# A change to a kernel

A Trainium2 kernel in raw Bass. Each change is traced through the code before it is run; then its result is given, and at the end why.

## The inputs

The reference program's inputs, by name, type and shape:

~~~text
x: float32 [2, 512, 256]
ctx_1024: float32 [2, 1024, 256]
mask_BxS2_if0: int32 [2, 1024]
g_xattn: float32 [4]
g_ffn: float32 [4]
L0_xattn_Wk: float32 [256, 256]
L0_xattn_bk: float32 [256]
L0_xattn_Wv: float32 [256, 256]
L0_xattn_bv: float32 [256]
L0_xattn_Wq: float32 [256, 256]
L0_xattn_bq: float32 [256]
L0_xattn_Woff: float32 [80, 256]
L0_xattn_boff: float32 [80]
L0_xattn_Wo: float32 [256, 256]
L0_xattn_bo: float32 [256]
L0_ffn_rhs: float32 [256, 256]
L1_xattn_Wq: float32 [16, 256, 8]
L1_xattn_Wk: float32 [16, 256, 8]
L1_xattn_Wv: float32 [16, 256, 8]
L1_xattn_Wo: float32 [128, 256]
L1_ffn_Wg: float32 [256, 8]
L1_ffn_bg: float32 [8]
L1_ffn_W1: float32 [8, 256, 1024]
L1_ffn_W2: float32 [8, 1024, 256]
L2_xattn_Wq: float32 [256, 256]
L2_xattn_bq: float32 [256]
L2_xattn_Wk: float32 [256, 256]
L2_xattn_bk: float32 [256]
L2_xattn_Wv: float32 [256, 256]
L2_xattn_bv: float32 [256]
L2_xattn_Wo: float32 [256, 256]
L2_xattn_bo: float32 [256]
L2_ffn_w1_w: float32 [1024, 256]
L2_ffn_w1_s: float32 [1024]
L2_ffn_w2_w: float32 [1024, 256]
L2_ffn_w2_s: float32 [1024]
L2_ffn_h1_w: float32 [1024, 1024]
L2_ffn_h1_s: float32 [1024]
L2_ffn_h2_w: float32 [1024, 1024]
L2_ffn_h2_s: float32 [1024]
L2_ffn_w3_w: float32 [256, 1024]
L2_ffn_w3_s: float32 [256]
L3_xattn_Wq: float32 [256, 32]
L3_xattn_bq: float32 [32]
L3_xattn_Wk: float32 [256, 32]
L3_xattn_bk: float32 [32]
L3_xattn_Wv: float32 [256, 32]
L3_xattn_bv: float32 [32]
L3_xattn_Wo: float32 [32, 256]
L3_xattn_bo: float32 [256]
L3_ffn_W_r: float32 [256, 256]
L3_ffn_W_k: float32 [256, 256]
L3_ffn_W_v: float32 [256, 256]
L3_ffn_mu_r: float32 [256]
L3_ffn_mu_k: float32 [256]
~~~

## The kernel

This version passes the check below. Parts that the changes do not touch are left out, as marked.

~~~python
from contextlib import ExitStack
import concourse.bass as bass
from concourse import mybir
F32 = mybir.dt.float32
BF16 = mybir.dt.bfloat16
F32R = mybir.dt.float32r
I32 = mybir.dt.int32
ALU = mybir.AluOpType
ACT = mybir.ActivationFunctionType
AX = mybir.AxisListType
P = 128
D = 256
DC = D // P
B = 2
S = 512
M = 1024
T = B * S
NT = T // P
QT = S // P
CT = B * M
NCT = CT // P
CH = 512
EPS_LN = 1e-5
MAGIC = 1.5 * 2.0**23
H0, HD0, NK = 16, 16, 5
HK = H0 * NK
LEFT = (-NK) // 2
WIN = 8
NWIN = 3
BACK = 5
ROWS = M + S + 8
ATT = {1: (16, 8, 256 ** -0.5), 2: (16, 16, 0.25), 3: (8, 4, 1.0 / float(32.0 ** 0.5))}
HG = 2
KT = M // P
PARTS = 2
PROD = 3
HALF_P = P // HG
SHIFT_ROWS = 2
SQ = 32
KQ_BUFS = 4
PROBS = 6
NGROUPS = {l: B * ATT[l][0] // HG for l in ATT}
GROUP0 = {l: sum(NGROUPS[i] for i in range(1, l)) for l in range(1, 5)}
EW = {l: ATT[l][0] * ATT[l][1] for l in ATT}
EC = {l: max(1, EW[l] // P) for l in ATT}
PREP0 = {l: sum(EC[i] * CT // CH for i in range(1, l)) for l in range(1, 5)}
QCH0 = {l: sum(EC[i] * T // CH for i in range(1, l)) for l in range(1, 5)}
GEN_STEPS = M // WIN - 1
GEN_LINKS = 10
def keys_and_queries(gi):
    return 16 * 2 * HG * (gi // KQ_BUFS + 1)
def cleared(l, g):
    return GROUP0[l] + l + g + 1
def contexts_read(l, g):
    return (GROUP0[l] + g) // 2 + 1 - (l - 1)
def chunk_rows(k):
    return chunk_of(k)[1]
def chunk_of(k):
    l = next(l for l in ATT if k < PREP0[l + 1])
    j = k - PREP0[l]
    return l, min(P, EW[l]), j // (CT // CH), j % (CT // CH)
LN_AT = {0: 0, 2: 1, 3: 2, 4: 3, 5: 4, 6: 5, 7: 6}
OUT_AT = {0: 0, 1: 1, 2: 2, 4: 3, 5: 4, 6: 5}
CTX_BANKS0 = {0: 0, 1: 2 * DC, 2: 2 * DC + 2 * EC[1], 3: 2 * DC + 2 * EC[1] + 2 * EC[2]}
HALVES = HG * QT * 2
# ... lines 66 to 72 stand in the diff
WEIGHT_SLOTS = (2, 6)
LN_HOLDS = {3: 8, 4: 60, 5: 22, 6: 12, 7: 16}
QUERY_HOLDS = {1: 16, 2: 20, 3: 22}
CTX_HOLD, UNIT_HOLD, MIX_HOLD = 14, 44, 22
COPY_SLOT = 1
CLEAR_SLOT = 1
CTX_SLOT = 4
XN0 = {s: s * NT for s in range(8)}
LATE_LOADS = 2 + 3 * 2 + 2 * 3
STORE_LAG = 3
PBUFS = 4
KCHUNKS = PREP0[4]
PREP_BANKS = (2, 3, 4, 5)
VW = sum(EW.values())
V0 = {l: sum(EW[i] for i in range(1, l)) for l in ATT}
RESTS = [0] * 6 + [1] * 3 + [2] * 6 + [1]
assert sum(RESTS) == KCHUNKS
KV_EARLY = (0, 1, 2, KT - 1)
LN0_BANKS = ((0, 1), (6, 7))
QT0_BANKS = ((6, 7), (0, 1))
FLAG_AT = QT
OUT0_BANKS = (6, 4)
TOKENS_AT_MAX, QUERY_AT_MAX, SPLIT_AT_MAX = 3, 7, 10
QT_BANKS = (0, 1, 6, 7)
KV_FIRST = QT + 2
KV_SEQ = [b * KT + i for b in range(B) for i in (0, KT - 1, *range(1, QT + 1))] + [b * KT + i for b in range(B) for i in range(QT + 1, KT - 1)]
assert KCHUNKS == 2 * NT == NCT
def schedule(l):
    steps, turns, u, total = [], 0, 0, NGROUPS[l] * HALVES
    batch = NGROUPS[l] // B
    finish = {}
    for b in range(B - 1):
        first = NGROUPS[l] * KT - LEAD // HG + 1
        assert first > (b + 1) * batch * KT + CTX_SLOT
        for i, step in enumerate([("heads", (b, c)) for c in range(EC[l])] + [("out", (b, i)) for i in range(2)]):
            finish[first + i] = step
        last = first + EC[l] + 2
        finish[last] = ("variance", b)
        finish[last + NORMAL_LAG] = ("normalise", b)
    def turn(kind, *what):
        nonlocal turns
        steps.append((kind, *what, turns))
        turns += 1
    def maxima(upto):
        nonlocal u
        while u < min(upto, total):
            turn("max", u)
            u += 1
            if l == 1 and u in (TOKENS_AT_MAX, QUERY_AT_MAX, SPLIT_AT_MAX):
# ... lines 122 to 128 stand in the diff
        steps.append(("normal", *steps[-1][1:]))
    for g in range(NGROUPS[l]):
        for kt in range(KT):
            sl = g * KT + kt
            maxima(LEAD + HG * sl - sl % 2)
            if u == total and LEAD + HG * (sl - 1) >= total and sl not in finish:
                for _ in range(TAIL_HOLDS):
                    turn("hold")
            steps.append(("score", g, kt))
            maxima(LEAD + HG * sl)
            if sl % 2 and sl >= VALUES_LAG:
                steps.append(("values", (sl - VALUES_LAG) // KT, (sl - VALUES_LAG) % KT // 2))
            if kt == COPY_SLOT and g:
                steps.append(("copy", g - 1))
            if kt == CTX_SLOT and g and g % 2 == 0:
                context(g - 1)
            if sl in finish and finish[sl][0] in ("heads", "out"):
                turn(*finish[sl])
            elif sl in finish:
                steps.append(finish[sl])
    steps += [("values", NGROUPS[l] - 1, m) for m in range((KT - VALUES_LAG + 1) // 2, KT // 2)] + [("copy", NGROUPS[l] - 1)]
    context(NGROUPS[l] - 1)
    steps.append(("tokens", 0))
    for c in range(EC[l]):
        turn("heads", (B - 1, c))
    for i in range(2):
        turn("out", (B - 1, i))
    return steps
E_MOE, F_MOE = 8, 1024
FM = F_MOE // P
CAP = 176
SUB = CAP // 2
OVER = (T - 1) // CAP
SLOT_ROWS = -(-(E_MOE + OVER) * CAP // P) * P
UP_PER_BANK = CH // CAP
MOE_BUFS = 3
F_GLU = 1024
NF = F_GLU // P
GC = F_GLU
UP_FS = GC // (2 * DC * P)
UP_CHUNKS = NF // UP_FS
W3_CHUNKS = NF * D // GC
GLU_HALF = list(range(UP_CHUNKS + 2 * NF))
W3_FIRST = len(GLU_HALF)
GLU_ORDER = GLU_HALF[:-NF] + [W3_FIRST + i for i in range(W3_CHUNKS)] + GLU_HALF[-NF:] + GLU_HALF
GLU_RAW = 3
TOKENS_AT = NF // 2
GLU_CHUNKS = W3_FIRST + W3_CHUNKS
SCAN_EACH = -(-GLU_CHUNKS // E_MOE)
BF16_REST = 0xFFFF
BLOCKS = 3 * NF
def raw_loads(n):
    return len(range(n % GLU_RAW, GLU_CHUNKS, GLU_RAW)) + n // GLU_RAW + 1
def glu_half(n):
    return int(n >= len(GLU_HALF) + W3_CHUNKS)
def glu_blocks(n):
    c = GLU_ORDER[n]
    return glu_half(n) * BLOCKS + ((c + 1) * UP_FS if c < UP_CHUNKS else NF + c + 1 - UP_CHUNKS)
def glu_buffer(n):
    return sum(c < W3_FIRST for c in GLU_ORDER[:n]) % 2
def build(nc, io):
    with ExitStack() as ctx:
        def sb(name, shape, dt=F32):
            return ctx.enter_context(nc.sbuf_tensor(name, shape, dt))
        def sem(name):
            return ctx.enter_context(nc.semaphore(name))
        st_bank = [ctx.enter_context(nc.psum_tensor(f"st_bank{i}", [P, 2, CH], F32)) for i in range(2)]
        bank = [st_bank[i // 2][:, i % 2, :] for i in range(4)]
        bank += [ctx.enter_context(nc.psum_tensor(f"bank{i}", [P, CH], F32))[:, :] for i in range(4, 8)]
        kv_table = nc.dram_tensor("kv_table", [B, ROWS, 2 * D], F32).ap()
        kparts = {l: nc.dram_tensor(f"kparts{l}", [ATT[l][0] * ATT[l][1], PROD, CT], F32).ap() for l in ATT}
        qparts = {l: nc.dram_tensor(f"qparts{l}", [ATT[l][0] * ATT[l][1], PROD, T], F32).ap() for l in ATT}
        slot_in = nc.dram_tensor("slot_in", [SLOT_ROWS, D], F32).ap()
        slot_out = nc.dram_tensor("slot_out", [SLOT_ROWS, D], F32).ap()
        x = sb("x", [P, NT, D])
        xn = sb("xn", [P, NT, D])
        xnT = sb("xnT", [P, DC, T])
        with nc.sbuf_tensor("ctxT", [P, DC, CT], F32) as ctxT:
            pass
        g_x = [sb(f"g_x{i}", [P, DC, T], F32R) for i in range(2)]
# ... lines 209 to 211 left out
        identb = sb("identb", [P, P], BF16)
# ... lines 213 to 215 left out
        before = sb("before", [P, P], BF16)
# ... lines 217 to 232 left out
        class Region:
            def __init__(self, at=0):
                self.at = at
            def take(self, shape, dt=F32):
# ... lines 237 to 240 left out
                ap = arena[:, self.at:self.at + words]
                self.at += words
                assert self.at <= ARENA, self.at
# ... lines 244 to 284 left out
        qp_mm, qp_hi, qp_lo = sem("qp_mm"), sem("qp_hi"), sem("qp_lo")
# ... lines 286 to 290 left out
        st_mm, exp_ready, pv_mm, pv_done = sem("st_mm"), sem("exp_ready"), sem("pv_mm"), sem("pv_done")
# ... lines 292 to 321 left out
        w0kv_at = r.at
        a_w0kv = r.take([DC, 2 * D])
        a_bkv = r.take([2 * D])
        w0q_at = r.at
# ... lines 326 to 330 left out
        kv0_at = r.at
# ... lines 332 to 343 left out
        end_l0 = r.at
# ... lines 345 to 352 left out
        assert r3.at <= w0q_at
# ... lines 354 to 374 left out
        after_att = r.at
# ... lines 376 to 389 left out
        sums = [r.take([2 * E_MOE]) for _ in range(4)]
# ... lines 391 to 398 left out
        assert r.at <= after_att
        r = Region(GLU_WORDS)
        assert r.at >= after_att
# ... lines 402 to 417 left out
        assert r.at <= kv0_at + 4 * 2 * D
        i8xq, i8xT = r.take([NT, D], BF16), r.take([DC, T], BF16)
        i8xr, i8xsc, i8sc_bc = r.take([NT]), r.take([NT]), r.take([D])
        assert r.at <= kv0_at + 4 * 2 * D + NT * D
# ... lines 422 to 436 left out
        def bc(ap, shape):
            return ap.to_broadcast(shape)
# ... lines 439 to 460 left out
        def _(sp):
# ... lines 462 to 544 left out
            def load_rows(l, g, dst, src, cols):
                H, dh, _ = ATT[l]
                gi, h0 = GROUP0[l] + g, (g % (H // HG)) * HG
                for i in range(HG):
                    head = src[(h0 + i) * dh:(h0 + i + 1) * dh, :, cols].rearrange("d c t -> (d c) t")
                    at = i * HALF_P + SHIFT_ROWS
                    sp.dma_start(dst[at:at + PROD * dh].bitcast(F32), head).then_inc(kq_ld[gi % KQ_BUFS], 16)
# ... lines 552 to 558 left out
            def queries_load(l, g):
# ... lines 560 to 564 left out
                k = QCH0[l] + g % (ATT[l][0] // HG) * HG * ATT[l][1] // P * 2 + b
                sp.wait_ge(qp_st[k % 2], 16 * PARTS * (k // 2 + 1))
                load_rows(l, g, Qc[gi % KQ_BUFS], qparts[l], slice(b * S, (b + 1) * S))
            def shift_load(l, g):
                gi = GROUP0[l] + g
                sp.wait_ge(max_lo, gi + 1)
                for i in range(SHIFT_ROWS):
                    sp.dma_start(Qc[gi % KQ_BUFS][i:i + HALF_P + 1:HALF_P].bitcast(F32).rearrange("h (q n) -> h q n", q=QT),
# ... lines 573 to 637 left out
            for slots in (slot_in, slot_out):
                sp.dma_start(slots.rearrange("(p a) d -> p (a d)", p=P).rearrange("p (k d) -> p k d", d=D // 2),
                             bc(zero_row[:].unsqueeze(1), [P, SLOT_ROWS // P * 2, D // 2])).then_inc(slots_zeroed, 16)
# ... lines 641 to 651 left out
        def _(pool):
# ... lines 653 to 656 left out
            pool.tensor_copy(identb[:], ident[:]).then_inc(consts_ready, 1)
# ... lines 658 to 677 left out
            for n in range(2 * NT):
# ... lines 679 to 682 left out
                if n < NT:
                    pool.wait_ge(q0_ready, t // 2 + 1)
                    pool.tensor_tensor(a_prod[n % 2], a_win[n % NWIN], bc(a_q0[:, t, :].unsqueeze(1), [P, WIN, D]), ALU.mult).then_inc(prod_ready, 1)
                else:
                    pool.wait_ge(attw_ready, t + 1)
                    pool.tensor_tensor(by_row(a_prod[n % 2]).rearrange("p (h d) j -> p j h d", h=H0), a_win[n % NWIN].rearrange("p j (h d) -> p j h d", h=H0),
                                       bc(a_A[t % 3].rearrange("p h j -> p j h").unsqueeze(3), [P, WIN, H0, HD0]), ALU.mult).then_inc(prod_ready, 1)
            def shift_rows(l, g, shifts, contexts):
# ... lines 691 to 695 left out
                for h in range(HG):
                    ins = pool.memset(Qc[gi % KQ_BUFS][h * HALF_P:h * HALF_P + SHIFT_ROWS].bitcast(F32), 0.0)
# ... lines 698 to 701 left out
            def attention(l):
# ... lines 703 to 709 left out
                for step in schedule(l):
# ... lines 711 to 722 left out
                    elif step[0] == "normal" and step[1] < NGROUPS[l] - 1:
# ... lines 724 to 730 left out
                        ch.link(pool.tensor_tensor(rsum_p, sums[:, :, :, dh], bc(minus_one[:, 0:1].unsqueeze(2), [P, QT, 2 * HG]), ALU.pow))
                        pool.tensor_tensor(dst, sums[:, :, :, 0:dh], bc(rsum_p.unsqueeze(3), [P, QT, 2 * HG, dh]), ALU.mult).then_inc(norm_ready, 1)
# ... lines 733 to 762 left out
        def _(act):
# ... lines 764 to 874 left out
            for g in range(KQ_BUFS):
                if g:
                    act.activation(Kc[g], bc(onesf[:, 0:1], [P, M]), ACT.Copy, scale=-1.0)
                act.activation(Qc[g], bc(zero_row[:, 0:1], [P, CH]), ACT.Copy).then_inc(kq_clear, 1)
# ... lines 879 to 890 left out
            def q_store(l, k, i):
                n, j = min(P, EW[l]), k - QCH0[l]
                c, q = j // 2, j % 2
                act.wait_ge(qp_lo if i else qp_hi, k + 1)
                rows, copies = qparts[l][c * P:c * P + n, :, q * CH:(q + 1) * CH], 1 if i else PARTS
                act.dma_start(rows[:, PARTS:] if i else rows[:, 0:PARTS],
                              bc(qph[k % 2][i][0:n].bitcast(F32).unsqueeze(1), [n, copies, CH])).then_inc(qp_st[k % 2], 16)
            def query_part(l, j):
                n, k = min(P, EW[l]), QCH0[l] + j
# ... lines 900 to 908 left out
            def attention(l):
                H, dh, scale = ATT[l]
                n = min(P, EW[l])
                if l > 1:
                    for j in range(QCH0[l + 1] - QCH0[l]):
                        query_part(l, j)
                        if j >= 1:
                            q_store(l, QCH0[l] + j - 1, 1)
                    q_store(l, QCH0[l + 1] - 1, 1)
# ... lines 918 to 1016 left out
        def _(pe):
            def hold_clock(n, b):
                for _ in range(n):
                    pe.matmul(bank[b], identb[:], bc(identb[:].unsqueeze(1), [P, CH // P, P]), start=True, stop=True)
# ... lines 1021 to 1123 left out
            def out0_bias(b):
                for i in range(QT // 2):
                    pe.matmul(bank[OUT0_BANKS[b] + i], onesf[0:1, :], bc(bo0[:].unsqueeze(1), [1, 2, D]), start=True, stop=False)
# ... lines 1127 to 1133 left out
            for c in range(DC):
                for i in range(DC):
                    ins = pe.transpose(bank[c][:, 0:D // 2].bitcast(BF16)[:, i * P:(i + 1) * P], i8wq[:, i, c * P:(c + 1) * P], identb[:])
# ... lines 1137 to 1139 left out
            for i in range(DC):
                ins = pe.matmul(bank[OUT0_BANKS[0]][:, i * P:(i + 1) * P], bc(i8wsc[:, i:i + 1], [P, P]), ident[:], start=True, stop=True)
            ins.then_inc(i8_bc, 1)
            def i8_transposes(b):
                pe.wait_ge(i8_qT, DC)
                for t in range(b * QT, (b + 1) * QT):
                    pe.wait_ge(i8_xq, t + 1)
                    for c in range(DC):
                        ins = pe.transpose(bank[b * DC + c][:, 0:CH // 2].bitcast(BF16)[:, (t % QT) * P:(t % QT + 1) * P], i8xq[:, t, c * P:(c + 1) * P], identb[:])
# ... lines 1149 to 1157 left out
                        ins.then_inc(out_mm, 2)
            i8_transposes(0)
            i8_products(0)
            def ln_transposes(stage, batches=range(B)):
                transposes(xn, xnT_mm, 0, D, xn_ready, XN0[stage], batches)
            def query_product(l, j):
                n, k = min(P, EW[l]), QCH0[l] + j
                c, q = j // 2, j % 2
                pe.wait_ge(xnT_ready, LN_AT[2 * l] * 4 + (2 if j == 0 else 4))
                for i in range(DC):
                    ins = pe.matmul(bank[j][0:n, :], w[l]["q"][:, i, c * P:c * P + n], xnT[:, i, q * CH:(q + 1) * CH], start=(i == 0), stop=(i == DC - 1))
                ins.then_inc(qp_mm, 1)
            def attention(l):
                H, dh, _ = ATT[l]
                n = min(P, EW[l])
                stage = 2 * l
                if l > 1:
                    for j in range(QCH0[l + 1] - QCH0[l]):
                        query_product(l, j)
                    hold_clock(QUERY_HOLDS[l], 4)
                else:
                    hold_clock(QUERY_HOLDS[l], 1)
                    pe.wait_ge(x_ready, stage * NT)
                order = schedule(l)
                rotation = [step for step in order if step[0] in ("max", "context", "heads", "out", "hold")]
                def bank_read(place):
                    step = rotation[place - len(TURN_BANKS)]
                    kind, what = step[0], step[1]
                    if kind == "hold":
                        return max_fin, GROUP0[l] + 1
                    if kind == "max":
                        return max_red, GROUP0[l] * HALVES + what + 1
                    if kind == "heads":
                        return ctxT_ready, CTX_BANKS0[l] + what[0] * EC[l] + what[1] + 1
                    if kind == "out":
                        return x_ready, stage * NT + what[0] * QT + what[1] * 2 + 2
                    if what < NGROUPS[l] - 1:
                        return ctx_read, contexts_read(l, what)
                    return norm_ready, (GROUP0[l] + what) // 2 + 1
                def row_max(u, place):
                    g, hh, qt, half = u // HALVES, u % HG, u // (2 * HG) % QT, u // HG % 2
                    gi, rows = GROUP0[l] + g, slice(hh * HALF_P, (hh + 1) * HALF_P)
                    if u % HALVES == 0:
                        pe.wait_ge(kq_clear, cleared(l, g))
                        pe.wait_ge(kq_ld[gi % KQ_BUFS], keys_and_queries(gi))
                    if place >= len(TURN_BANKS):
                        pe.wait_ge(*bank_read(place))
                    pe.matmul(bank[TURN_BANKS[place % 3]], Qc[gi % KQ_BUFS][rows, qt * P:(qt + 1) * P], Kc[gi % KQ_BUFS][rows, half * CH:(half + 1) * CH],
                              start=True, stop=True).then_inc(max_mm, 1)
                def hold_bank(place):
                    pe.wait_ge(*bank_read(place))
                    rows = slice(place % 3 % HG * HALF_P, (place % 3 % HG + 1) * HALF_P)
                    pe.matmul(bank[TURN_BANKS[place % 3]], identb[rows], bc(identb[rows].unsqueeze(1), [HALF_P, CH // P, P]), start=True, stop=True)
                def score(g, kt):
                    gi = GROUP0[l] + g
                    sl = gi * KT + kt
                    if sl == GROUP0[l] * KT:
                        pe.wait_ge(qp_lo, QCH0[l + 1])
                    if kt == 0:
                        pe.wait_ge(shift_ld[gi % KQ_BUFS], 16 * SHIFT_ROWS * (gi // KQ_BUFS + 1))
                    if sl >= 2:
                        pe.wait_ge(exp_ready, sl - 1)
                    for hh in range(HG):
                        rows = slice(hh * HALF_P, (hh + 1) * HALF_P)
                        ins = pe.matmul(st_bank[sl % 2][:, hh, :], Kc[gi % KQ_BUFS][rows, kt * P:(kt + 1) * P], Qc[gi % KQ_BUFS][rows, :], start=True, stop=True)
                    ins.then_inc(st_mm, 1)
                def values(g, m):
                    gi = GROUP0[l] + g
                    b, h0 = g // (H // HG), (g % (H // HG)) * HG
                    sl = gi * KT + 2 * m
                    pe.wait_ge(exp_ready, sl + 2)
                    if m == 0:
                        pe.wait_ge(pv_evac, gi) if g else pe.wait_ge(pv_done, l)
                    for i in range(2):
                        for hh in range(HG):
                            tiles = prob[(sl + i) % PROBS][:, hh, :].rearrange("p (j a q) -> p a j q", a=2, q=P)
                            for a in range(2):
                                at = (a * HG + hh) * 32
                                ins = pe.matmul(bank[7][at:at + dh + 1, 0:D], vaug[l][:, b * KT + 2 * m + i, h0 + hh, :], tiles[:, a],
                                                start=(m == 0 and i == 0), stop=(m == KT // 2 - 1 and i == 1))
# ... lines 1238 to 1245 stand in the diff
                    pe.wait_ge(*bank_read(place))
                    turned = bank[TURN_BANKS[place % 3]].rearrange("p (t r e) -> p t r e", t=QT, r=2)
                    for i in range(2):
                        for j in range(QT // 2):
                            ins = pe.transpose(turned[:, 2 * j:2 * j + 2, i, :], pvs[i][:, j * P:(j + 1) * P], ident[:])
                    ins.then_inc(pv_tr, 1)
                def turn_heads(which, place):
                    b, c = which
                    pe.wait_ge(norm_ready, (GROUP0[l] + (b + 1) * NGROUPS[l] // B) // 2)
                    pe.wait_ge(*bank_read(place))
                    for q in range(QT):
                        ins = pe.transpose(bank[TURN_BANKS[place % 3]][0:n, q * P:(q + 1) * P], xn[:, b * QT + q, c * P:c * P + n], ident[:])
                    ins.then_inc(ctxT_mm, 1)
                def output(which, place):
                    b, i = which
                    pe.wait_ge(ctxT_ready, CTX_BANKS0[l] + (b + 1) * EC[l])
                    pe.wait_ge(*bank_read(place))
                    for j in range(2):
                        t = b * QT + 2 * i + j
                        o = bank[TURN_BANKS[place % 3]][:, j * D:(j + 1) * D]
                        for c in range(EC[l]):
                            ins = pe.matmul(o, xnT[0:n, c, t * P:(t + 1) * P], w[l]["o"][:, c, :], start=(c == 0), stop=(c == EC[l] - 1 and l == 1))
                        if l > 1:
                            ins = pe.matmul(o, onesf[0:1, :], w[l]["bo"][:], start=False, stop=True)
                        ins.then_inc(out_mm, 1)
                if l == 1:
                    pe.wait_ge(prepv_evac, NCT)
                for step in order:
                    if step[0] == "max":
                        row_max(*step[1:])
                    elif step[0] == "hold":
                        hold_bank(*step[1:])
                    elif step[0] == "warm":
                        warm()
                    elif step[0] == "score":
                        score(*step[1:])
                    elif step[0] == "values":
                        values(*step[1:])
                    elif step[0] == "context":
                        turn_context(*step[1:])
                    elif step[0] == "tokens":
                        ln_transposes(2 * l + 1, [step[1]])
                    elif step[0] == "late tokens":
                        ln_transposes(2, [1])
                    elif step[0] == "late query":
                        query_product(1, 1)
                    elif step[0] == "heads":
                        turn_heads(*step[1:])
                    elif step[0] == "out":
                        output(*step[1:])
            ln_transposes(2, [0])
            query_product(1, 0)
            i8_transposes(1)
            i8_products(1)
            attention(1)
            hold_clock(LN_HOLDS[3], 2)
            ln_transposes(3, [1])
            pe.wait_ge(xnT_ready, (LN_AT[3] + 1) * 4)
            pe.wait_ge(moe_small, 32)
            for t in range(NT):
                o = bank[6][:, t * E_MOE:(t + 1) * E_MOE]
                for i in range(DC):
                    ins = pe.matmul(o, xnT[:, i, t * P:(t + 1) * P], wg[:, i, :], start=(i == 0), stop=(i == DC - 1))
            ins.then_inc(lg_mm, 1)
            for l in (2, 3):
                o = bank[5][0:1, (l - 2) * D:(l - 1) * D]
                for c in range(EC[l]):
                    pe.matmul(o, w[l]["bv"][:, c:c + 1], w[l]["o"][:, c, :], start=(c == 0), stop=False)
                ins = pe.matmul(o, onesf[0:1, 0:1], w[l]["bo"][:], start=False, stop=True)
            ins.then_inc(prepv_mm, 1)
            pe.wait_ge(onehot_ready, 1)
            pe.wait_ge(consts_ready, 6)
            hots = onehot_b.rearrange("p t e -> p (t e)")
            pe.matmul(bank[7][:, 0:NT * E_MOE], before[:], hots, start=True, stop=False)
            for k in range(1, NT):
                pe.matmul(bank[7][:, k * E_MOE:NT * E_MOE], onesb[:], hots[:, 0:(NT - k) * E_MOE], start=False, stop=(k == NT - 1))
            pe.matmul(bank[4][:, 0:NT * E_MOE], onesb[:], hots, start=True, stop=True).then_inc(rank_mm, 1)
            pe.wait_ge(mask_ready, 1)
            pe.wait_ge(prepv_evac, NCT + 1)
            pe.matmul(bank[5][:, 0:NT * E_MOE], onesf[:], mskd.rearrange("p t e -> p (t e)"), start=True, stop=True).then_inc(den_mm, 1)
# ... lines 1326 to 1396 left out
            def gated_unit(low_weights):
                def split_products(out, weights, tokens, weights_stay, first, last):
                    pairs = [(0, 0), (0, 1)] + [(1, 0)] * low_weights
                    for i, (a, b) in enumerate(pairs):
# ... lines 1401 to 1403 left out
                for n, c in enumerate(GLU_ORDER):
# ... lines 1405 to 1409 left out
                    if c < UP_CHUNKS:
                        pe.wait_ge(tokens_split, (h + 1) * DC)
                        for i in range(UP_FS):
# ... lines 1413 to 1416 left out
                            for j in range(2):
                                for k in range(DC):
                                    at = (j * DC + k) * UP_FS * P + i * P
                                    ins = split_products(bank[2 * j + f % 2], [v[:, at:at + P] for v in wbuf], [v[:, k, h * CH:(h + 1) * CH] for v in g_x], True,
# ... lines 1421 to 1480 left out
        def _(dve):
# ... lines 1482 to 1552 left out
            def locations(b):
                return bc(a_loc[:, b * QT:(b + 1) * QT].unsqueeze(2), [P, QT, HK])
            def sample_mod(b):
                us, ps, ts, length = points[b], steps_ps[b], steps_sb[b], a_msum[:, b:b + 1]
                dve.wait_ge(off_mm, QT * (b + 1))
                ch.link(dve.tensor_tensor(by_tile(us), by_tile(us), bc(a_boff.unsqueeze(1), [P, QT, HK]), ALU.add))
# ... lines 1559 to 1600 left out
            def general(col, tiles, use):
# ... lines 1602 to 1605 left out
                for t in tiles:
# ... lines 1607 to 1612 left out
                    with dve.Fori(1, M // WIN) as s:
# ... lines 1614 to 1621 left out
                        step(dve.tensor_tensor(a_gW, bc(a_u[:, t, :].unsqueeze(2), [P, HK, WIN]), bc(a_gpos.unsqueeze(1), [P, HK, WIN]), ALU.subtract))
# ... lines 1623 to 1628 left out
            def more_scores(t, step, loaded, used):
                loaded()
                step(dve.tensor_tensor(gwin, gwin, bc(a_q0[:, t, :].unsqueeze(1), [P, WIN, D]), ALU.mult))
                used(scores0(gwin, S_hj[2]))
                step(dve.tensor_tensor(hkj(a_tmp), hkj(a_gW), bc(S_hj[2].unsqueeze(2), [P, H0, NK, WIN]), ALU.mult))
                step(dve.tensor_reduce(a_small[:, 0:HK], a_tmp, AX.X, ALU.add))
                step(dve.tensor_tensor(a_sc[:, t, :], a_sc[:, t, :], a_small[:, 0:HK], ALU.add))
            def more_context(t, step, loaded, used):
                step(dve.tensor_tensor(a_tmp, a_gW, bc(a_sc[:, t, :].unsqueeze(2), [P, HK, WIN]), ALU.mult))
                step(dve.tensor_reduce(a_A[0], a_tmp.rearrange("p (h k) j -> p h j k", h=H0), AX.X, ALU.add))
                loaded()
                step(dve.tensor_tensor(gwin.rearrange("p j (h d) -> p j h d", h=H0), gwin.rearrange("p j (h d) -> p j h d", h=H0),
                                       bc(a_A[0].rearrange("p h j -> p j h").unsqueeze(3), [P, WIN, H0, HD0]), ALU.mult))
# ... lines 1642 to 1646 left out
            def each_sample(per_head, b):
                return bc(per_head[:, rows_b[b]].unsqueeze(2), [P, QT * H0, NK])
            def weigh_scores(t):
                dve.wait_ge(w_ready, t + 1)
                return dve.tensor_tensor(hkj(a_tmp), hkj(a_W[:, t]), bc(S_hj[t % 2].unsqueeze(2), [P, H0, NK, WIN]), ALU.mult)
            def weigh(t):
# ... lines 1653 to 1656 left out
                return dve.tensor_tensor(tmp_hjk.rearrange("p h j k -> p h k j"), hkj(a_W[:, t]),
                                         bc(a_sc[:, t, :].rearrange("p (h k) -> p h k", h=H0).unsqueeze(3), [P, H0, NK, WIN]), ALU.mult)
# ... lines 1659 to 1785 left out
            def split_queries(l, first, last):
                n = min(P, EW[l])
                for j in range(first, last):
                    k = QCH0[l] + j
# ... lines 1790 to 1795 left out
                    ins.then_inc(qp_lo, 1)
# ... lines 1797 to 1799 left out
            def attention(l):
# ... lines 1801 to 1827 left out
                def normalise_context(g, place):
# ... lines 1829 to 1836 left out
                    dve.tensor_tensor(dst, turned[:, :, :, 0:dh], bc(rsum.unsqueeze(3), [P, QT, 2 * HG, dh]), ALU.mult).then_inc(norm_ready, 1)
                for step in schedule(l):
                    if step[0] == "late split":
                        split_queries(1, 1, 2)
                    elif step[0] == "max":
                        if step[1] == 8 and l > 1:
                            split_queries(l, 2, QCH0[l + 1] - QCH0[l])
# ... lines 1844 to 1870 left out
            ch.link(dve.tensor_tensor(lgs, lg, bc(bg.unsqueeze(1), [P, NT, E_MOE]), ALU.add))
            ch.link(dve.tensor_reduce(lgm, lgs, AX.X, ALU.max))
            dve.tensor_tensor(lgs, lgs, bc(lgm, [P, NT, E_MOE]), ALU.subtract).then_inc(lg_exp_in, 1)
# ... lines 1874 to 1884 left out
            ch.link(dve.tensor_tensor(lge, lge, bc(lgz, [P, NT, E_MOE]), ALU.mult))
            ch.link(dve.tensor_reduce(lgm, lge, AX.X, ALU.max))
            ch.link(dve.tensor_tensor(lgs, lge, bc(lgm, [P, NT, E_MOE]), ALU.is_ge))
            ch.link(dve.tensor_tensor(lgs, lgs, bc(first_best.unsqueeze(1), [P, NT, E_MOE]), ALU.mult))
            ch.link(dve.tensor_reduce(idx2, lgs, AX.X, ALU.max))
            dve.tensor_tensor(onehot_b, lgs, bc(idx2, [P, NT, E_MOE]), ALU.is_equal).then_inc(onehot_ready, 1)
            ch.link(dve.tensor_tensor(lgs, lgs, bc(idx2, [P, NT, E_MOE]), ALU.is_equal))
# ... lines 1892 to 1894 left out
            ch.link(dve.tensor_tensor(over_cmp, bc(counts.unsqueeze(1), [P, OVER, E_MOE]), limits, ALU.is_gt))
# ... lines 1896 to 1902 left out
            for src, dst in ((rank, rank_tok), (bc(unit_base.unsqueeze(1), [P, NT, E_MOE]), base_tok), (bc(over_base.unsqueeze(1), [P, NT, E_MOE]), over_tok)):
# ... lines 1904 to 1915 left out
            ch.link(dve.tensor_tensor(gate, mskd, bc(den.unsqueeze(1), [P, NT, E_MOE]), ALU.mult))
# ... lines 1917 to 2016 left out
            def gated_unit(low_weights):
# ... lines 2018 to 2024 left out
                for n, c in enumerate(GLU_ORDER):
# ... lines 2026 to 2119 left out
~~~

## The check

Each version is built for the chip and then run in the instruction-level simulator with its race detector on. The run must end, and the outputs must be finite and agree with the reference within bounds. A version can fail by a data race, a semaphore race, a deadlock, NaN or inf, wrong values, a read of memory that it has not written, or a refusal by the build. The simulator fills memory that was never written with NaN and refuses most reads of bytes that still belong to an earlier tile.

## Change 1, to the kernel above

~~~diff
--- before.py
+++ after.py
@@ -66,7 +66,7 @@
 LEAD = HALVES + 12
 VALUES_LAG = 3
 TAIL_HOLDS = 2
-LEAD_HOLDS = 6
+WARM_FROM, LEAD_HOLDS = 14, 4
 TURN_BANKS = (4, 5, 6)
 NORMAL_LAG = 4
 WEIGHTS_AT = 4
@@ -122,7 +122,7 @@
                 steps.append((("late tokens", "late query", "late split")[(TOKENS_AT_MAX, QUERY_AT_MAX, SPLIT_AT_MAX).index(u)],))
             if u % HALVES == 0:
                 steps.append(("shift", u // HALVES - 1))
-            if u <= LEAD and u % HG == 0:
+            if WARM_FROM <= u <= LEAD and u % HG == 0:
                 steps.append(("warm",))
     def context(g):
         turn("context", g)
@@ -1238,8 +1238,11 @@
                     ins.then_inc(pv_mm, 1)
                 def warm():
                     pe.wait_ge(pv_done, l)
+                    pe.wait_ge(qp_lo, QCH0[l + 1])
                     for _ in range(LEAD_HOLDS):
-                        pe.matmul(bank[7][:, D:2 * D], identb[0:HALF_P], bc(identb[0:HALF_P].unsqueeze(1), [HALF_P, D // P, P]), start=True, stop=True)
+                        for hh, out in enumerate((bank[7][:, D:2 * D], bank[3][:, D:2 * D])):
+                            eye = identb[hh * HALF_P:(hh + 1) * HALF_P]
+                            pe.matmul(out, eye, bc(eye.unsqueeze(1), [HALF_P, D // P, P]), start=True, stop=True)
                 def turn_context(g, place):
                     gi = GROUP0[l] + g
                     pe.wait_ge(pv_evac, gi + 1)
~~~

### Trace

1. Hunks.
   - `LEAD_HOLDS` goes from 6 to 4, and `WARM_FROM = 14` is new.
   - In `schedule`, "warm" now needs 14 <= u <= LEAD. It takes no turn.
   - `warm()` adds a wait `qp_lo >= QCH0[l+1]`. Each round issues two matmuls: rows 0-63 of `identb` into `bank[7][:, 256:512]`, and rows 64-127 into `bank[3][:, 256:512]`.

2. Schedule numbers. HALVES = 2*4*2 = 16, so LEAD = 28. The first `maxima(LEAD + HG*sl - sl % 2)` with sl = 0 runs u to 28. Warm steps fall at u = 14, 16, ..., 28, which is eight per layer. Formerly they fell at 2, 4, ..., 28. At u = 16, "shift" precedes "warm". `context` reads `steps[-1]` straight after its own `turn`, so warm cannot enter it. `rotation` filters by kind and omits warm, so places are unchanged.

3. Can the new wait deadlock? EW = 128, 256, 32, so EC = 1, 2, 1 and QCH0 = 0, 2, 6, 8. The waits are `qp_lo` >= 2, 6, 8.
   - Layer 1: PE runs `query_product(1, 1)` after 7 maxima. DVE meets "late split" after 10 maxima, before handling max 10.
   - PE reaches the first warm after issuing max 13, whose place is 13. `bank_read(13)` is `rotation[10]`, so it waits `max_red >= GROUP0*HALVES + 11`, which is max 10's reduction.
   - DVE reaches max 10 only after issuing the late split, so all the inputs that split waits for had already arrived.
   - Layer 2: `split_queries(2, 2, 4)` is met at max 8, again before max 10. In layer 3 that call is range(2, 2), empty.
   - The earlier splits stand in left-out lines of DVE. Later splits follow them in index order, with `k` compared to cumulative counts, so nothing printed places them after max 10. The wait needs no product that PE has still to issue.

4. Is `qp_lo` a clean wait? The printed increment is DVE's `ins.then_inc(qp_lo, 1)`. The values are cumulative, and PE waits for the same value again in `score` at the layer's first slice. No clear appears. This closes the semaphore question.

5. Bank 3 is `st_bank[1][:, 1, :]`. Does another engine still read it at u = 14?
   - Layer 2: `query_product` writes `bank[j]` for j = 0..3, so j = 3 is bank 3. ACT makes the high part and DVE the low part. `q_store` shows the order hi (`qp_hi`), then lo (`qp_lo`). The added wait for 6 covers chunk k = 5, the one in bank 3, so its last reader has finished.
   - Layer 3: query products use banks 0 and 1. Earlier token transposes, if in bank 3, are evacuated before `query_product(3, 1)`, which waits `xnT_ready` for `LN_AT[6]*4 + 4`.
   - Layer 1: `i8_transposes(1)` writes banks 2 and 3. The body of `i8_products` is left out, but its operands must come from evacuated transposes. The late token transposes come at u = 3, and `query_product(1, 1)` waits `xnT_ready >= 8` at u = 7. Values preparation is closed by `prepv_evac >= NCT` before the loop.

6. Does warm disturb scores? Score slice 0 uses `st_bank[0]`, banks 0 and 1. Slice 1 is the first in bank 3 and comes after all warms. ACT's exponentials of the previous layer in bank 3 precede the new layer's tokens. PE matmuls complete in program order, and `start=True` in `score` overwrites with fresh bits.

7. Row tiles. The Trainium skill's PSUM page says TensorE writes from different row tiles of one tiling mode into one bank and quadrant at once collide. In warm, hh = 0 always takes bank 7 and hh = 1 always bank 3, so the two overlapping tiles use distinct banks. The next writer of bank 3 is score hh = 1, on rows 64-127, the same row tile. A neighbouring `row_max` uses banks 4-6. No new pair shares a bank.

8. Bank 7. Warm still waits `pv_done >= l`, and `values` starts its group later with `start=True`, after the last warm (first at sl = 3). No open group exists in bank 7 or 3 for the warm's start flag to damage.

9. What did the removed warms (u = 2..12) carry? Only their `pv_done` wait. From place 3 on, `row_max` guards its own banks through `bank_read`, and `values` with g = 0 waits `pv_done >= l` itself. Could the late tokens at u = 3 have leaned on it? The waits inside `transposes` are left out; no printed line ties them to `pv_done`.

10. Operands. `eye` is [64, 128] bf16, the moving operand [64, 2, 128], and the output [128, 256] fp32, 1 KiB within one bank. Start partition 64 matches the row slices of `Kc` and `Qc`. Pool wrote all of `identb` with `tensor_copy(identb[:], ident[:])`, and earlier transposes already use it whole. Warm results are never read: slice 1 rewrites all 512 columns of bank 3, and `values` uses columns 0-255 of bank 7.

11. Weighing. The riskiest new access is the write of bank 3 in layer 2 over query chunk 5. `pe.wait_ge(qp_lo, QCH0[l + 1])` closes it, and max 10's reduction shows that this wait cannot block. The remaining doubt is the left-out transposes in layer 1. The forecast is a pass.

Verdict before the run: it passes the check (chance of passing: 90 in 100).

### Result

The version passed the check. It also gave the right result on a Trainium2 chip.

## Why change 1 passed

A near version failed with a data race:

~~~text
PsumBankConflict: PSUM bank conflict (core 0): PE WRITE(bank7) and the earlier PE WRITE(bank7) both use PSUM bank 7, partitions 0-31, and nothing orders them: the earlier instruction is PE instruction #282 and engine PE is only synchronized with PE instructions through #263. PSUM collision: two Tensor Engine matmuls from different row tiles (stationary operands at SBUF partitions 0 and 64, tiling mode 64x128) write the same PSUM bank quadrant (partitions 0-127 and 0-127) without ordering. The PE array runs different row tiles of one tiling mode concurrently; on trn2 this is NRT error 1004 (PSUM_COLLISION) at 4 or more fp32 columns per matmul and silently wrong sums at 1-2 columns.
[cut]
~~~

From that version to this one:

~~~diff
--- before.py
+++ after.py
@@ -67,5 +67,5 @@
 VALUES_LAG = 3
 TAIL_HOLDS = 2
-LEAD_HOLDS = 8
+WARM_FROM, LEAD_HOLDS = 14, 4
 TURN_BANKS = (4, 5, 6)
 NORMAL_LAG = 4
@@ -123,5 +123,5 @@
             if u % HALVES == 0:
                 steps.append(("shift", u // HALVES - 1))
-            if u <= LEAD and u % HG == 0:
+            if WARM_FROM <= u <= LEAD and u % HG == 0:
                 steps.append(("warm",))
     def context(g):
@@ -1239,8 +1239,9 @@
                 def warm():
                     pe.wait_ge(pv_done, l)
+                    pe.wait_ge(qp_lo, QCH0[l + 1])
                     for _ in range(LEAD_HOLDS):
-                        for hh in range(HG):
-                            at = D + hh * P
-                            pe.matmul(bank[7][:, at:at + P], identb[hh * HALF_P:(hh + 1) * HALF_P], identb[hh * HALF_P:(hh + 1) * HALF_P], start=True, stop=True)
+                        for hh, out in enumerate((bank[7][:, D:2 * D], bank[3][:, D:2 * D])):
+                            eye = identb[hh * HALF_P:(hh + 1) * HALF_P]
+                            pe.matmul(out, eye, bc(eye.unsqueeze(1), [HALF_P, D // P, P]), start=True, stop=True)
                 def turn_context(g, place):
                     gi = GROUP0[l] + g
~~~

The riskiest point is the second row tile. The old `warm()` used only `identb[0:HALF_P]`; the new one adds rows 64-127, and nothing waits between its matmuls. The line `for hh, out in enumerate((bank[7][:, D:2 * D], bank[3][:, D:2 * D]))` gives each row tile its own bank.

The near version sent both halves to `bank[7][:, at:at + P]`, at columns 256-383 and 384-511. Its message names this fault: two PE writes to bank 7, stationary operands at partitions 0 and 64, with PE synchronised only through #263 when #282 is the earlier write. Disjoint columns do not help. The deciding rule is in the message and on the Trainium skill's PSUM page: different row tiles of one tiling mode may not write one bank and quadrant at once.

Bank 3 brings its own duty. In layer 2 `query_product` writes `bank[3]` for chunk 5. The added `pe.wait_ge(qp_lo, QCH0[l + 1])` waits for 6, so DVE's low part of that chunk is done. The wait cannot block: max 13 already waits for the reduction of max 10, which DVE reaches after the late split (layer 1) or the split at max 8 (layer 2). The next bank 3 writer, `score` with hh = 1, is the same row tile.

The trace in hindsight. The forecast was right. Step 7 decided it: hh = 0 always in bank 7, hh = 1 always in bank 3. Steps 3 and 5 close the new wait and the new bank. The recount agrees: LEAD 28, eight warm steps, waits of 2, 6 and 8.

Step 5 takes the order of high part before low part from `q_store`, which only waits on two separate counters; the split bodies are left out. Its layer 1 account of `i8_products`, and step 9's doubt about `transposes`, also rest on left-out lines. The clean run settles both for the checker, and the correct chip result agrees.

To carry over. When filler matmuls start to use a second row tile, check that no two row tiles of one tiling mode write one PSUM bank and quadrant unordered, whatever their columns. For the bank newly taken, find the wait that covers its last reader, and check that this wait can be met at that place.
